# A change to a kernel

A Trainium2 kernel in raw Bass. Each change is traced through the code before it is run; then its result is given, and at the end why.

## The inputs

From the reference program:

~~~python
kernel_name = 'mk_xattn_ffn_d1_seqx_r4_57e658'
~~~

The reference program's inputs, by name, type and shape:

~~~text
x: float32 [4, 512, 256]
ctx_1024: float32 [4, 1601, 256]
L0_xattn_Wq: float32 [256, 256]
L0_xattn_bq: float32 [256]
L0_xattn_Wk: float32 [256, 256]
L0_xattn_bk: float32 [256]
L0_xattn_Wv: float32 [256, 256]
L0_xattn_bv: float32 [256]
L0_xattn_Wo: float32 [256, 256]
L0_xattn_bo: float32 [256]
L0_ffn_gate_w: float32 [8, 256]
L0_ffn_w_up: float32 [8, 768, 256]
L0_ffn_w_down: float32 [8, 256, 384]
L0_ffn_sg_gate: float32 [384, 256]
L0_ffn_sg_up: float32 [384, 256]
L0_ffn_sg_down: float32 [256, 384]
~~~

## The kernel

This version passes the check below. Parts that the changes do not touch are left out, as marked.

~~~python
from contextlib import ExitStack
import concourse.bass as bass
from concourse import mybir
P = 128
F32 = mybir.dt.float32
F32R = mybir.dt.float32r
BF16 = mybir.dt.bfloat16
I32 = mybir.dt.int32
ALU = mybir.AluOpType
ACT = mybir.ActivationFunctionType
AX = mybir.AxisListType
NUM_HEADS = 16
# ... lines 13 to 15 left out
DMA = 16
def build(nc, x, ctxT, wqT, bq, wkT, bk, wvT, bv, woT, bo, gwT, wupT, wdnT, sgT, suT, sdT, out):
    B, S, D = x.shape
    H = NUM_HEADS
    DK = D // H
    HG = P // 32
    NG = H // HG
    HH = P // DK
    C = D // P
    QT = S // P
    N = B * S
    T = N // P
    E = gwT.shape[1]
    HALF = sgT.shape[1]
    M = HALF // P
    TOP_K = 2
    NT = (TOP_K * N + E * (P - 1)) // P
    NT += 1 - NT % 2
    assert M == B - 1
    NJ = TOP_K * T
# ... lines 36 to 42 stand in the diff
    K_PART = (0, 1, 0, 1, 2, 0)
    ROWS = DK * len(Q_PART)
    PAIR_OF_ONES = 1.0 + 0x3F80 * 2.0 ** -23
    assert S == 512 and D == 256 and H == 2 * HH and ROWS == 96
    with ExitStack() as ctx:
        def sb(name, shape, dt=F32):
            return ctx.enter_context(nc.sbuf_tensor(name, shape, dt))
        def sem(name):
            return ctx.enter_context(nc.semaphore(name))
        xn_d = nc.dram_tensor("normed_rows", (N + P, D + WHO), F32, kind="Internal").ap()
        acc = [nc.dram_tensor(f"sum_rows{i}", (N + P, D), F32, kind="Internal").ap() for i in range(2)]
        A = ctx.enter_context(nc.psum_tensor("set_a", [P, 4, 512], F32))
        Bk = ctx.enter_context(nc.psum_tensor("set_b", [P, 4, 512], F32))
        pv_bank = Bk[:, 3, :]
        xs_all = sb("x_res", [P, T, D])
        with nc.sbuf_tensor("w_down", [P, M, E * D], F32) as wdn:
            pass
        wdn_lo = sb("w_down_lo", [P, M, E * D], F32R)
        wsg = sb("w_sg", [P, C, HALF])
        wsu = sb("w_su", [P, C, HALF])
        wsd = sb("w_sd", [P, M, D])
        gw = sb("gate_w", [P, C, 32])
        ident = sb("ident", [P, P])
        identb = sb("identb", [P, P], BF16)
        maskb = sb("maskb", [P, P], BF16)
        beforeb = sb("beforeb", [P, P], BF16)
# ... lines 69 to 73 left out
        stats = sb("stats", [P, T, 6])
        st_a = sb("st_a", [P, T])
        st_c = sb("st_c", [P, T])
        mean = sb("mean", [P, T])
        rstd = sb("rstd", [P, T])
        std = sb("std", [P, T])
# ... lines 80 to 85 left out
        with nc.sbuf_tensor("e_hT_hi", [P, 2, M, P], F32R) as e_hT_hi, \
                nc.sbuf_tensor("e_hT_lo", [P, 2, M, P], F32R) as e_hT_lo:
            pass
        moe = sb("moe", [P, MOE])
# ... lines 90 to 101 left out
        wdn_hi = sb("w_down_hi", [P, M, E * D], F32R)
# ... lines 103 to 112 left out
        pT_at = [sum(HG * (S - P * j) for j in range(k)) for k in range(QT + 1)]
        pT_all = part(pT_at[QT])
        pT = [pT_all[:, pT_at[k]:pT_at[k + 1]].rearrange("p (h q) -> p h q", h=HG) for k in range(QT)]
        qstack = part(2 * HH * S // 2).bitcast(BF16).rearrange("p (a h n) -> p a h n", a=2, h=HH)
        kstack = part(2 * HH * S // 2).bitcast(BF16).rearrange("p (a h n) -> p a h n", a=2, h=HH)
        val = part(2 * S).rearrange("p (a n) -> p a n", a=2)
        rem = part(2 * S).rearrange("p (a n) -> p a n", a=2)
        parts = part(2 * 3 * S // 2).bitcast(BF16).rearrange("p (a i n) -> p a i n", a=2, i=3)
# ... lines 121 to 123 left out
        mrows = part(S // 2).bitcast(BF16)
        vaug = part(QT * H * 32).rearrange("p (k h w) -> p k h w", k=QT, h=H)
        oT = part(NG * S).rearrange("p (g n) -> p g n", g=NG)
        attn = part(QT * D).rearrange("p (k d) -> p k d", k=QT)
        attnT = part(C * S).rearrange("p (c n) -> p c n", c=C)
        cV = part(C * S).rearrange("p (c n) -> p c n", c=C)
# ... lines 130 to 133 left out
        bv_bc = part(D)
        bo_bc = part(D)
        rc = part(QT * H).rearrange("p (k h) -> p k h", k=QT)
        bqc = part(2)
        bkc = part(2)
        zeros = part(D + WHO)
        xs = [attn, attnT.rearrange("p c (k d) -> p (c k) d", d=D)]
        parts_of(moe, MOE)
        xn2 = part(T * D).rearrange("p (t d) -> p t d", t=T)
        xn2T = part(C * N).rearrange("p (c n) -> p c n", c=C)
        sg = part(M * S).rearrange("p (m n) -> p m n", m=M)
        lgT = sg[:, 0, :]
        TE = T * E
        parts_of(moe, MOE)
        part(2 * 2 * M * P)
        e_sg = part(2 * HALF).rearrange("p (a d) -> p a d", a=2)
        e_h = part(2 * HALF).rearrange("p (a d) -> p a d", a=2)
        e_y = xn2T[:, 0, 0:2 * D].rearrange("p (a d) -> p a d", a=2)
        y_sum = [wup[:, i, 0:T * D].rearrange("p (t d) -> p t d", t=T) for i in range(2)]
        parts_of(router, ROUTER)
        def te():
            return part(TE).rearrange("p (t e) -> p t e", e=E)
        lg, io, io8, oh1, oh2, ra, rb, rslot = (te() for _ in range(8))
        selb = part(TE // 2).bitcast(BF16).rearrange("p (t e) -> p t e", e=E)
        m1, m2, i1, i2, dl, ex, sm = (part(T) for _ in range(7))
        k128 = part(E * T).rearrange("p (e k) -> p e k", e=E)
        upto = part(E * E).rearrange("p (a b) -> p a b", a=E)
        tot, tiles_of, ends, base = (part(E) for _ in range(4))
# ... lines 162 to 168 left out
        who = part(T * WHO).rearrange("p (t i) -> p t i", t=T)
# ... lines 170 to 189 left out
        rows_in = [sem(f"rows_in{g}") for g in range(NG)]
# ... lines 191 to 196 left out
        lt_full, lt_read, lg_read, logits_full, route, d_ready, ex_ready, sel_ready = (sem(n) for n in
            ("lt_full", "lt_read", "lg_read", "logits_full", "route", "d_ready", "ex_ready", "sel_ready"))
# ... lines 199 to 201 left out
        s_up, s_sg, s_h, s_y, s_yfree = (sem(n) for n in ("s_up", "s_sg", "s_h", "s_y", "s_yfree"))
# ... lines 203 to 206 left out
        y_in = [[sem(f"y_in{i}_{c}") for c in range(B)] for i in range(2)]
# ... lines 208 to 215 left out
        def heads_in_bank(k):
            return 1 if k < 2 else min(HG, 512 // (S - k * P))
        R_JOBS = [(k, h, heads_in_pair(k)) for k in range(QT - 1, -1, -1) for h in range(0, HG, heads_in_pair(k))]
        A_GRP = len(R_JOBS)
        A_PRO = 3 + 2 * A_GRP
        A_PER = NG * A_GRP + 2 + 2 + 1 + 1
        A_ALL = A_PRO + B * A_PER - 2 * A_GRP - 3
        S_JOBS = [(k, h, heads_in_bank(k)) for k in range(QT) for h in range(0, HG, heads_in_bank(k))]
        S_N = len(S_JOBS)
        B_SLOT = S_N + 1
        SLOT = [("R", 0), ("PV", 0), ("R", 1), ("PV", 1), ("R", 2),
                ("S", 0), ("R", 3), ("S", 1), ("R", 4), ("S", 2), ("S", 3), ("R", 5), ("S", 4), ("S", 5),
# ... lines 228 to 235 stand in the diff
        A_TILES = [range(i, min(i + 3, C * QT)) for i in range(0, C * QT, 3)]
        NA = len(A_TILES)
        LN_JOB, MAX_0 = (0, 1, 2, 3), B
        B_GRP0 = B + 1
        B_ATT = B_GRP0 + B_SLOT
        B_PER = NG * B_SLOT + NA
        B_LAST = B_ATT + B * B_PER - B_SLOT - 1 - NA
        B_LN2 = [B_LAST, B_LAST + C, B_LAST + 2 * C + NA, B_LAST + 3 * C + NA]
# ... lines 244 to 258 left out
        def _(sp):
# ... lines 260 to 262 left out
            def load_ctx(b, done):
                sp.dma_start(cT[:, :, b * S:(b + 1) * S],
                             ctxT[b].rearrange("(c p) n -> p c n", p=P)[:, :, 0:S]).then_inc(done, DMA)
# ... lines 266 to 275 left out
            def stack_part(g, u, a, part):
                half, mine = g // 2, slice(g % 2 * 64, g % 2 * 64 + 64)
                heads = slice(g % 2 * HG, g % 2 * HG + HG)
                dst, order = ((qstack, Q_PART), (kstack, K_PART))[a]
                sp.wait_ge((part1_ready, part2_ready, parts_ready)[part], 2 * u + a + 1)
                for j, part_of in enumerate(order):
# ... lines 282 to 299 left out
            def batch(b, final):
                n_b = B_ATT + b * B_PER
                if not final:
                    sp.wait_ge(a_full, A_PRO + b * A_PER - 1)
                    sp.dma_start(cV, ctxT[bass.ds(b + 1, 1)].rearrange("o (c p) n -> p (o c) n", p=P)[:, :, 0:S]
                                 ).then_inc(ld_cv, DMA)
                if not final:
                    stack(0, 2 * b + 2)
                if not final:
                    sp.wait_ge(b_full, n_b + B_SLOT)
                    stack(1, 2 * b + 2)
                if final:
                    sp.wait_ge(max_in, DMA * NG * B)
# ... lines 313 to 315 left out
                    for rows in acc:
                        sp.dma_start(rows[0:N].rearrange("(t p) d -> p t d", p=P),
                                     zeros[:, 0:D].rearrange("p (o d) -> p o d", o=1).to_broadcast([P, T, D])
                                     ).then_inc(acc_zeroed, DMA)
                else:
                    stack(2, 2 * b + 3)
                    sp.wait_ge(b_full, n_b + 3 * B_SLOT)
# ... lines 323 to 330 left out
            def rows_of(dram, b):
                return dram[b * S:(b + 1) * S, 0:D].rearrange("(k p) d -> p k d", p=P)
            for b in range(B - 1):
                sp.wait_ge(xs_ready, B + b + 1)
                sp.dma_start(rows_of(xn_d, b), xn2[:, b * QT:(b + 1) * QT, :]).then_inc(xn_stored, DMA)
            sp.wait_ge(a_free, A_ALL)
            sp.wait_ge(pad_rows, DMA)
            sp.wait_ge(acc_zeroed, 2 * DMA)
            for c in range(C):
                sp.dma_start(wup[:, c, :], wupT[c * P:(c + 1) * P]).then_inc(ld_up, DMA)
# ... lines 341 to 347 stand in the diff
            sp.wait_ge(stored, DMA * 2 * B)
        @block.gpsimd
        def _(pool):
            g = nc.gpsimd
            g.memset(ident[:], 0.0).then_inc(pads, 1)
            pool.wait_ge(pads, 1)
            g.affine_select(out=ident[:], in_=ident[:], compare_op=ALU.not_equal, fill=1.0, base=0,
                            pattern=[[-1, P]], channel_multiplier=1).then_inc(consts, 1)
            g.memset(identb[:], 0.0).then_inc(pads, 1)
            g.memset(maskb[:], 0.0).then_inc(pads, 1)
            g.memset(beforeb[:], 0.0).then_inc(pads, 1)
# ... lines 359 to 361 left out
            g.affine_select(out=identb[:], in_=identb[:], compare_op=ALU.not_equal, fill=1.0, base=0,
# ... lines 363 to 365 left out
            g.affine_select(out=beforeb[:], in_=beforeb[:], compare_op=ALU.is_ge, fill=1.0, base=0,
# ... lines 367 to 376 left out
            def add_bo(b):
                rows = xs_all[:, bass.ds(b * QT, QT), :]
                g.tensor_tensor(rows, rows, bo_bc.rearrange("p (o d) -> p o d", o=1).to_broadcast([P, QT, D]),
                                ALU.add).then_inc(bo_added, 1)
            def pool_turn(signal, count):
                pool.wait_ge(signal, count)
# ... lines 383 to 392 left out
            def mask_group(n, last=False, split=None):
                if split is not None:
                    remainders(split)
                for k in range(QT):
                    if k == 2 and split is not None:
                        part3(split)
# ... lines 399 to 409 left out
            with pool.Fori(0, B - 1) as b:
                for s in range(NG):
                    mask_group(B_ATT + b * B_PER + s * B_SLOT, split={0: 2 * b + 2, 2: 2 * b + 3}.get(s))
                    if s == 1:
                        add_bo(b)
            for s in range(NG - 1):
                mask_group(B_ATT + (B - 1) * B_PER + s * B_SLOT, last=s == NG - 2)
# ... lines 417 to 419 left out
            g.iota(io, [[0, T], [1, E]], base=0, channel_multiplier=0,
                   allow_small_or_imprecise_dtypes=True).then_inc(rconsts, 1)
            g.iota(io8, [[0, T], [1, E]], base=E, channel_multiplier=0,
                   allow_small_or_imprecise_dtypes=True).then_inc(rconsts, 1)
            g.iota(k128, [[0, E], [P, T]], base=0, channel_multiplier=0,
# ... lines 425 to 431 left out
            def count(dst, pattern, base, per_partition):
                g.iota(dst, pattern, base=base, channel_multiplier=per_partition,
                       allow_small_or_imprecise_dtypes=True).then_inc(rconsts, 1)
            count(io_slot, [[1, P]], 0, 0)
            count(io_tile, [[1, NT]], 0, 0)
            count(row_of, [[0, TOP_K], [P, T]], -N, 0)
            count(io_p, [[0, 1]], 0, 1)
            count(io_np, [[0, 1]], N, 1)
# ... lines 440 to 447 left out
            def add_rows(t):
                i = SUM_OF[t]
# ... lines 450 to 465 left out
        def _(pe):
            mm, tr = nc.tensor.matmul, nc.tensor.transpose
# ... lines 468 to 476 left out
            def rowmax_scores(g, j, n, par):
# ... lines 478 to 481 left out
                for i in range(heads):
                    h = g % 2 * HG + h0 + i
                    dst = pair(A, par)[:, i // in_bank, i % in_bank * w:(i % in_bank + 1) * w]
                    mm(dst, qstack[0:ROWS, g // 2, h, k * P:w], kstack[0:ROWS, g // 2, h, 0:w],
                       start=True, stop=False)
                    last = mm(dst[:, k * P:w], identb[:], maskb[:], start=False, stop=True)
                last.then_inc(a_full, 1)
            def maxima(n, par, g_count, first=False):
# ... lines 490 to 492 left out
                for k in range(QT):
                    last = mm(bank(par)[0:3 * HG, k * P:(k + 1) * P],
                              mparts[:, k].rearrange("p i h -> p (i h)"), identb[:], start=True, stop=True)
                last.then_inc(b_full, 1)
            def scoresT(g, j, n, par):
                pe.wait_ge(b_free, n - 2)
                k, h0, heads = S_JOBS[j]
                w = S - k * P
                for i in range(heads):
                    h = g % 2 * HG + h0 + i
                    last = mm(bank(par)[:, i * w:(i + 1) * w], kstack[0:ROWS + 3, g // 2, h, k * P:(k + 1) * P],
                              qstack[0:ROWS + 3, g // 2, h, k * P:S], start=True, stop=True)
                last.then_inc(b_full, 1)
            def probs_v(g, count, k):
                if k == 0:
                    pe.wait_ge(pv_free, count)
                pe.wait_ge(p_masked, count * QT + k + 1)
                for h in range(HG):
                    last = mm(pv_bank[32 * h:32 * h + 32, k * P:S], vaug[:, k, HG * g + h, :],
# ... lines 512 to 514 left out
            def project_v(n, par, b, src=cV, tiles=range(QT)):
                if tiles[0] == 0:
                    pe.wait_ge(a_free, n - 1)
                    if src is cV:
                        pe.wait_ge(ld_cv, DMA * b)
                for k in tiles:
                    for c in range(C):
                        last = mm(pair(A, par)[:, k // 2, (k % 2) * D:(k % 2 + 1) * D],
                                  src[:, c, k * P:(k + 1) * P], wv[:, c, :], start=c == 0, stop=c == C - 1)
                if tiles[-1] == QT - 1:
                    last.then_inc(a_full, 1)
            def project(par, a, half, b):
                w, src = ((wq, xnT), (wk, cT))[a]
                for c in range(C):
# ... lines 529 to 538 stand in the diff
            pe.wait_ge(ld_k, 2 * DMA)
            project(0, 1, 0, 0)
            pe.wait_ge(b_free, 1)
            pe.wait_ge(ld_q, 3 * DMA)
            project(0, 0, 0, 0).then_inc(a_full, 1)
            project(1, 1, 1, 0)
            project(1, 0, 1, 0).then_inc(a_full, 1)
            pe.wait_ge(ld_v, DMA * 2)
            project_v(2, 2, 0, cT)
# ... lines 548 to 558 left out
            def slot(g, count, n_b, par_b, rows=None, projection=None, wait_rows=None, order=SLOT):
                at = 0
                if projection:
                    projection(*rows)
                    at = 1
                if wait_rows:
                    pe.wait_ge(*wait_rows)
                for kind, j in order:
                    if kind == "R" and rows:
                        rowmax_scores((g + 1) % NG, j, rows[0] + at + j, rows[1] + at + j)
                    elif kind == "PV":
                        probs_v((g - 1) % NG, count - 1, j)
                    elif kind == "S":
                        if j == 0 and order is FIRST:
                            pe.wait_ge(b_free, B_GRP0)
                        if j == 0:
# ... lines 575 to 580 stand in the diff
            pe.wait_ge(ld_ctx, DMA * (B - 1))
            pe.wait_ge(ld_o, DMA * 2)
            pe.wait_ge(a_free, A_PRO)
            def ln2_transposes(b):
                pe.wait_ge(xs_ready, B + b + 1)
                for c in range(C):
                    n = B_LN2[b] + c
                    pe.wait_ge(b_free, n - 2)
                    for j in range(QT):
                        last = tr(bank(n)[:, j * P:(j + 1) * P], xn2[:, b * QT + j, c * P:(c + 1) * P], ident[:])
                    last.then_inc(b_full, 1)
            def logits(b):
# ... lines 593 to 595 left out
                dst = pv_bank[:, b * P:(b + 1) * P] if b < B - 1 else A[:, 3, 0:P]
                for c in range(C):
                    for j in range(QT):
                        last = mm(dst[32 * j:32 * j + 32, :], gw[:, c, :],
                                  xn2T[:, c, b * S + j * P:b * S + (j + 1) * P], start=c == 0, stop=c == C - 1,
                                  tile_position=(0, 32 * j))
                return last
            def logits_t(b):
                return tr(A[:, 2, b * P:(b + 1) * P], lgT[:, b * P:(b + 1) * P], ident[:])
            def batch(b, final):
                n_a, par_a = A_PRO + b * A_PER, A_PRO
                n_b, par_b = B_ATT + b * B_PER, B_ATT
                count = b * NG
                def next_half(half):
                    def projection(n, par):
                        pe.wait_ge(a_free, n - 1)
                        project(par, 0, half, b + 1)
                        project(par, 1, half, b + 1).then_inc(a_full, 1)
                    return None if final else projection
                for g in range(1, NG):
                    wait_rows = ((rows_in[g + 1], DMA * 12 * (b + 1)) if g + 1 < NG else
# ... lines 617 to 623 stand in the diff
                        n_b, par_b = n_b + 1, par_b + 1
                    n_b, par_b = n_b + S_N, par_b + S_N
                if final:
                    for k in range(QT):
                        probs_v(NG - 1, count + NG - 1, k)
                    ln2_transposes(0)
                    n_b, par_b = n_b + C, par_b + C
                else:
                    slot(0, count + NG, n_b, par_b, (n_a, par_a), wait_rows=(rows_in[1], DMA * 12 * (b + 2)))
                    n_a, par_a = n_a + A_GRP, par_a + A_GRP
                    n_b, par_b = n_b + B_SLOT, par_b + B_SLOT
                pe.wait_ge(pv_free, count + NG)
                for i in range(2):
                    pe.wait_ge(a_free, n_a - 1)
                    for k in range(2):
                        for g in range(NG):
                            q = 2 * i + k
                            last = tr(pair(A, par_a)[:, k, g * P:(g + 1) * P], oT[:, g, q * P:(q + 1) * P], ident[:])
                    last.then_inc(a_full, 1)
                    n_a, par_a = n_a + 1, par_a + 1
                if not final:
                    project_v(n_a, par_a, b + 1, tiles=range(QT - 1))
                else:
                    ln2_transposes(1)
                    n_b, par_b = n_b + C, par_b + C
                pe.wait_ge(a_free, n_a)
                for tiles in A_TILES:
                    pe.wait_ge(b_free, n_b - 2)
                    for i, ck in enumerate(tiles):
                        c, k = divmod(ck, QT)
                        last = tr(bank(par_b)[:, i * P:(i + 1) * P], attn[:, k, c * P:(c + 1) * P], ident[:])
                    last.then_inc(b_full, 1)
                    n_b, par_b = n_b + 1, par_b + 1
                if final:
# ... lines 658 to 662 left out
                pe.wait_ge(b_free, n_b)
                for k in range(QT):
                    for c in range(C):
                        last = mm(pair(A, par_a)[:, k // 2, (k % 2) * D:(k % 2 + 1) * D],
                                  attnT[:, c, k * P:(k + 1) * P], wo[:, c, :], start=c == 0, stop=c == C - 1)
                last.then_inc(a_full, 1)
                if not final:
# ... lines 670 to 673 left out
            gu = [(A[:, 0, :], A[:, 1, :]), (A[:, 2, :], A[:, 3, :])]
            def shared_up(b, lo=0, hi=M):
                for m in range(lo, hi):
                    n = b * M + m
                    if n > 1:
                        pe.wait_ge(s_h, n - 1)
                    for w, dst in zip((wsg, wsu), gu[n % 2]):
                        for c in range(C):
                            last = mm(dst, w[:, c, m * P:(m + 1) * P], xn2T[:, c, bass.ds(b * S, S)],
                                      start=c == 0, stop=c == C - 1)
                    last.then_inc(s_up, 1)
            def shared_down(b):
                pe.wait_ge(s_yfree, b + 1)
                for m in range(M):
                    pe.wait_ge(s_h, b * M + m + 1)
                    for j in range(QT):
                        last = mm(Bk[:, 2 + j // 2, (j % 2) * D:(j % 2 + 1) * D], sg[:, m, j * P:(j + 1) * P],
                                  wsd[:, m, :], start=m == 0 and j % 2 == 0, stop=m == M - 1,
# ... lines 692 to 708 left out
            mm(rank, beforeb[:], selb, start=True, stop=False, skip_group_check=True)
            for s in range(1, T):
                mm(rank[:, s:T, :], onesb[:], selb[:, 0:T - s, :], start=False, stop=s == T - 1,
                   skip_group_check=True)
            for t in range(T):
                last = mm(Bk[:, 3, 0:E], onesb[:], selb[:, t, :], start=t == 0, stop=t == T - 1)
# ... lines 715 to 720 left out
            for j in range(NJ):
                last = mm(Bk[:, 0, 0:NCOL * NT], at_slot[:, j, :],
# ... lines 723 to 735 left out
            def up(t, a, e):
                pe.wait_ge(e_xTr, t + 1)
                for i in range(2):
                    for c in range(C):
                        cols = bass.ds(e * (2 * HALF) + i * HALF, HALF)
                        dst = A[:, 2 * a + i, 0:HALF]
                        mm(dst, e_xT_hi[:, a, c, :], wup_hi[:, c, cols], start=c == 0, stop=False)
                        mm(dst, e_xT_hi[:, a, c, :], wup_lo[:, c, cols], start=False, stop=False)
                        last = mm(dst, e_xT_lo[:, a, c, :], wup_hi[:, c, cols], start=False, stop=c == C - 1)
                last.then_inc(e_up, 1)
            def hidden_t(t, a, first=False):
# ... lines 747 to 749 left out
                for m in range(M):
                    last = tr(Bk[:, 1, m * P:(m + 1) * P], e_h[:, a, m * P:(m + 1) * P], ident[:])
                last.then_inc(e_ht, 1)
            def down(t, a, e):
# ... lines 754 to 757 left out
                for m in range(M):
                    mm(dst, e_hT_hi[:, a, m, :], wdn_hi[:, m, cols], start=m == 0, stop=False)
                    mm(dst, e_hT_hi[:, a, m, :], wdn_lo[:, m, cols], start=False, stop=False)
                    last = mm(dst, e_hT_lo[:, a, m, :], wdn_hi[:, m, cols], start=False, stop=m == M - 1)
# ... lines 762 to 770 left out
            pe.wait_ge(s_h, (B - 1) * M)
# ... lines 772 to 778 left out
            def slot(t, a, x, filled, more=True):
                e_down = expert(t - 3)
                if more:
                    rows_t(t + 1, 1 - a, x, filled)
                hidden_t(t - 2, a)
                e_up = expert(t)
                down(t - 3, 1 - a, e_down)
                up(t, a, e_up)
            pe.wait_ge(dn_lo, 2 * M)
            LOOPS = (NT - 4) // NX
            with pe.Fori(0, LOOPS) as i:
                for j in range(NX):
                    slot(NX * i + 3 + j, (3 + j) % 2, j, i + 2)
            for t in range(3 + NX * LOOPS, NT):
                slot(t, t % 2, (t + 1) % NX, (t + 1) // NX + 1, t + 1 < NT)
            e_last = [expert(t) for t in range(NT - 3, NT)]
            hidden_t(NT - 2, (NT - 2) % 2)
            down(NT - 3, (NT - 3) % 2, e_last[0])
            hidden_t(NT - 1, (NT - 1) % 2)
            down(NT - 2, (NT - 2) % 2, e_last[1])
            down(NT - 1, (NT - 1) % 2, e_last[2])
# ... lines 800 to 804 left out
        def _(act):
# ... lines 806 to 810 left out
            def part1(u, n, moved=None):
                if moved is not None:
                    groups, count = moved
                    for g in groups:
                        act.wait_ge(rows_in[g], DMA * 12 * count)
# ... lines 816 to 822 left out
            def ln_copy(b):
                act.wait_ge(b_full, LN_JOB[b] + 1)
                copy(xnT[:, :, b * S:(b + 1) * S], Bk[:, 0:C, :]).then_inc(b_free, 1)
            def stack_part(g, a, part):
                mine, heads = slice(g * 64, g * 64 + 64), slice(g * HG, g * HG + HG)
                dst, order = ((qstack, Q_PART), (kstack, K_PART))[a]
                act.wait_ge((part1_ready, part2_ready, parts_ready)[part], a + 1)
                for j, part_of in enumerate(order):
# ... lines 831 to 847 left out
            deviations(1, QT, T)
            for part in range(3):
                stack_part(1, 1, part)
            ln_copy(1)
            nc.scalar.activation(credit[:, 2:3], ident[:, 0:1], ACT.Exp)
            ln_copy(2)
            part1(1, 1, ((0, 1), 1))
            ln_copy(3)
            max_rows(MAX_0, B + 2, 0)
            part2(1)
            def down_hi(i):
# ... lines 859 to 865 stand in the diff
                    if rows is not None and j == MAX_AT:
                        max_rows(n, par, rows)
                        n, par = n + 1, par + 1
                    act.wait_ge(b_full, n + 1)
                    nc.scalar.activation(pT[k][:, h:h + heads, :], bank(par)[:, 0:heads * (S - k * P)],
                                         ACT.Exp).then_inc(b_free, 1)
# ... lines 872 to 879 stand in the diff
                    n = B_LN2[b] + c
                    act.wait_ge(b_full, n + 1)
                    copy(xn2T[:, c, b * S:(b + 1) * S], bank(n)).then_inc(b_free, 1)
            def p_v(g, count):
                act.wait_ge(pv_full, count + 1)
                copy(oT[:, g, :], pv_bank).then_inc(pv_free, 1)
            def batch(b, final):
# ... lines 887 to 900 stand in the diff
                    ln2_copies(0)
                    ln2_copies(1)
                    n, par = n + 2 * C, par + 2 * C
                else:
                    n, par = exps(n, par, (NG - 1, count + NG - 1), 1)
                for tiles in A_TILES:
                    act.wait_ge(b_full, n + 1)
                    w = len(tiles) * P
                    copy(attnT.rearrange("p c n -> p (c n)")[:, tiles[0] * P:tiles[0] * P + w],
                         bank(par)[:, 0:w]).then_inc(b_free, 1)
                    n, par = n + 1, par + 1
            exps(B_GRP0, B_GRP0, None, 1)
            with act.Fori(0, B - 1) as b:
                batch(b, False)
            batch(B - 1, True)
            def logits_copy(i, cols, src):
                act.wait_ge(lt_full, i + 1)
                copy(lgT[:, cols], src).then_inc(lt_read, 1)
# ... lines 919 to 924 stand in the diff
            ln2_copies(3)
# ... lines 926 to 939 stand in the diff
            for m in range(M):
                shared_silu(1, m)
            act.wait_ge(lists_ready, 1)
            act.wait_ge(who_stored, DMA)
            hi_parts(range(EARLY, EARLY + 1))
            shared_silu(2, 0)
            hi_parts(range(EARLY + 1, EARLY + 2))
            shared_silu(2, 1)
# ... lines 948 to 952 left out
            def silu(t, a):
                act.wait_ge(e_up, t + 1)
                nc.scalar.activation(e_sg[:, a, :], A[:, 2 * a, 0:HALF], ACT.Silu).then_inc(e_sgr, 1)
            def hidden_t(t, a):
                act.wait_ge(e_ht, t + 1)
                copy(e_hT_hi[:, a], Bk[:, 1, 0:M * P].rearrange("p (c n) -> p c n", c=M)).then_inc(e_hThi, 1)
            rows_t(0, 0)
            shared_silu(2, 2)
# ... lines 961 to 967 left out
            def slot(t, a):
                rows_t(t + 1, 1 - a)
                hidden_t(t - 2, a)
                silu(t, a)
            with act.Fori(0, (NT - 5) // 2) as i:
                for j in range(2):
                    slot(2 * i + 3 + j, (3 + j) % 2)
            slot(NT - 2, (NT - 2) % 2)
# ... lines 976 to 979 left out
            for m in range(M):
                shared_silu(3, m)
            o_t = out.rearrange("b (k p) d -> p (b k) d", p=P)
            for c in range(2 * B):
# ... lines 984 to 987 left out
                two = slice(2 * c, 2 * c + 2)
                nc.scalar.dma_start(o_t[:, two, :], xs_all[:, two, :]).then_inc(stored, DMA)
        @block.vector
        def _(dve):
            v = nc.vector
            def moments(i, lo, hi, seen):
# ... lines 994 to 1000 left out
                v.scalar_tensor_tensor(out=a, in0=a, scalar=0.25, in1=a, op0=ALU.mult,
                                       op1=ALU.mult).then_inc(ln_step, 1)
                v.tensor_scalar(mean_, mean_, 0.5, None, ALU.mult).then_inc(mean_done, 1)
                v.tensor_scalar(c, c, 1.0 / D, EPS, ALU.mult, ALU.add).then_inc(mean_done, 1)
# ... lines 1005 to 1010 left out
            def normalised(b, dst):
                for j in range(QT):
                    t = b * QT + j
                    last = v.tensor_scalar(dst(j), xs_all[:, bass.ds(t, 1), :], mean[:, bass.ds(t, 1)],
                                           rstd[:, bass.ds(t, 1)], ALU.subtract, ALU.mult)
# ... lines 1016 to 1020 left out
            def values(n, half, par):
                dve.wait_ge(a_full, n + 1)
                for a, (bias, scale) in enumerate(((bqc, SCALE), (bkc, 1.0))):
                    last = v.tensor_scalar(val[:, a, :], pair(A, par)[:, a, :], bias[:, half:half + 1], scale,
                                           ALU.add, ALU.mult)
# ... lines 1026 to 1045 left out
            moments(1, QT, T, T)
            def add_v(n, par):
                dve.wait_ge(a_full, n + 1)
                vv = pair(A, par).rearrange("p a (k h i) -> p (a k) h i", k=2, h=H)
# ... lines 1050 to 1059 left out
            def rowmax(j, n, par):
                k, h, heads = R_JOBS[j]
                dve.wait_ge(a_full, n + 1)
                if k:
                    src = pair(A, par)[:, :, 0:heads // 2 * (k + 1) * P].rearrange("p a (h n) -> p a h n",
                                                                                 h=heads // 2)
                    dst = mneg[:, k, h:h + heads].rearrange("p (a h) -> p a h", a=2)
                else:
                    src = pair(A, par)[:, 0, :].rearrange("p (h n) -> p h n", h=HG)
# ... lines 1069 to 1089 left out
            def batch(b, final):
                n, par = A_PRO + b * A_PER, A_PRO
                for g in range(1, NG + 1):
                    splits = g in (1, 3) and not final
                    if final and g >= NG - 1:
# ... lines 1095 to 1101 left out
                    max_parts(n, b * NG + g + 2)
                if final:
                    for i in range(2 * M):
                        down_lo(i)
                    moments(2, 0, T - QT, 2 * T - QT)
                    normalised(0, ln2_row(0)).then_inc(xs_ready, 1)
                    normalised(1, ln2_row(1)).then_inc(xs_ready, 1)
                for i in range(2):
                    dve.wait_ge(a_full, n + 1)
                    o = pair(A, par).rearrange("p k (h w) -> p k h w", w=32)
# ... lines 1112 to 1114 left out
                    v.tensor_tensor(attn[:, 2 * i:2 * i + 2, :].rearrange("p k (h i) -> p k h i", h=H),
                                    o[:, :, :, 0:DK],
                                    rci.rearrange("p k (h o) -> p k h o", o=1).to_broadcast([P, 2, H, DK]),
                                    ALU.mult).then_inc(a_free, 1)
                    n, par = n + 1, par + 1
                if not final:
                    add_v(n, par)
                    n, par = n + 1, par + 1
                if final:
# ... lines 1124 to 1126 left out
                rows = xs_all[:, bass.ds(b * QT, QT), :]
                v.tensor_tensor(rows, pair(A, par).rearrange("p a (k d) -> p (a k) d", k=2), rows,
                                ALU.add).then_inc(a_free, 1)
                dve.wait_ge(a_free, n + 1)
                for j in range(QT):
                    v.bn_stats(stats[:, bass.ds(b * QT + j, 1), :],
                               xs_all[:, bass.ds(b * QT + j, 1), :]).then_inc(st_done, 1)
            def ln2_row(b):
                return lambda j: xn2[:, b * QT + j:b * QT + j + 1, 0:D]
            with dve.Fori(0, B - 1) as b:
                batch(b, False)
# ... lines 1138 to 1143 stand in the diff
                ins.then_inc(route, 1)
                dve.wait_ge(route, steps[0])
            def over_e(col):
                return col.rearrange("p (t o) -> p t o", o=1).to_broadcast([P, T, E])
            dve.wait_ge(logits_full, 1)
# ... lines 1149 to 1158 stand in the diff
                v.tensor_tensor(rows, Bk[:, 2:4, :].rearrange("p a (k d) -> p (a k) d", k=2), rows,
                                ALU.add).then_inc(s_yfree, 1)
            link(v.tensor_reduce(m1, lg, AX.X, ALU.max))
            link(v.tensor_tensor(ra, lg, over_e(m1), ALU.is_equal))
            link(v.scalar_tensor_tensor(out=ra, in0=ra, scalar=-float(E), in1=io8, op0=ALU.mult, op1=ALU.add))
            link(v.tensor_reduce(i1, ra, AX.X, ALU.min))
            link(v.tensor_tensor(oh1, io, over_e(i1), ALU.is_equal))
            link(v.scalar_tensor_tensor(out=rb, in0=oh1, scalar=LOWEST, in1=lg, op0=ALU.mult, op1=ALU.add))
            link(v.tensor_reduce(m2, rb, AX.X, ALU.max))
            link(v.tensor_tensor(ra, rb, over_e(m2), ALU.is_equal))
            link(v.scalar_tensor_tensor(out=ra, in0=ra, scalar=-float(E), in1=io8, op0=ALU.mult, op1=ALU.add))
            link(v.tensor_reduce(i2, ra, AX.X, ALU.min))
            link(v.tensor_tensor(oh2, io, over_e(i2), ALU.is_equal))
            v.tensor_tensor(dl, m2, m1, ALU.subtract).then_inc(d_ready, 1)
            v.tensor_tensor(selb, oh1, oh2, ALU.add).then_inc(sel_ready, 1)
            for k, i_k in enumerate((i1, i2)):
                v.tensor_copy(who[:, :, TOP_K + k:TOP_K + k + 1], i_k.rearrange("p (t o) -> p t o", o=1))
            dve.wait_ge(ex_ready, 1)
            link(v.tensor_scalar(sm, ex, 1.0, None, ALU.add))
            v.reciprocal(who[:, :, 0:1], sm.rearrange("p (t o) -> p t o", o=1)).then_inc(who_ready, 1)
# ... lines 1179 to 1185 stand in the diff
            link(v.tensor_tensor(k128, tot.rearrange("p (e o) -> p e o", o=1).to_broadcast([P, E, T]), k128,
                                 ALU.is_gt))
            link(v.tensor_reduce(tiles_of, k128, AX.X, ALU.add))
            link(v.tensor_tensor(ee, tiles_of.rearrange("p (o e) -> p o e", o=1).to_broadcast([P, E, E]), upto,
                                 ALU.mult))
            link(v.tensor_reduce(ends, ee, AX.X, ALU.add))
            link(v.tensor_tensor(base, ends, tiles_of, ALU.subtract))
            v.scalar_tensor_tensor(
                out=rslot, in0=base.rearrange("p (o e) -> p o e", o=1).to_broadcast([P, T, E]), scalar=float(P),
                in1=Bk[:, 2, 0:TE].rearrange("p (t e) -> p t e", e=E), op0=ALU.mult, op1=ALU.add
# ... lines 1196 to 1199 left out
            link(v.tensor_reduce(tnum, tcmp, AX.X, ALU.add))
            link(v.tensor_scalar(expert_f[:], tnum, float(E - 1), None, ALU.min))
            v.tensor_copy(expert_of[:], expert_f[:]).then_inc(experts_known, 1)
            for k, oh in enumerate((oh1, oh2)):
                link(v.tensor_tensor(oh, oh, rslot, ALU.mult))
                link(v.tensor_reduce(slotf[:, k, :], oh, AX.X, ALU.add))
            shared_h(0, 1)
            link(v.tensor_scalar(slot_hi, slotf, 1.0 / P, -0.5 + 0.5 / P, ALU.mult, ALU.add))
# ... lines 1208 to 1219 stand in the diff
                for j in js:
                    k, t = divmod(j, T)
                    last = v.tensor_scalar(at_slot[:, j, :], io_slot, slot_lo[:, k, t:t + 1], None, ALU.is_equal)
                return last
            def lo_part(i):
                dve.wait_ge(up_hi, i + 1)
                v.tensor_tensor(piece(wup_lo, i), piece(wup, i), piece(wup_hi, i), ALU.subtract).then_inc(up_lo, 1)
            hot_slots(range(0, T))
            shared_y(0)
            hot_slots(range(T, T + T // 2))
            shared_h(1, 0)
            hot_slots(range(T + T // 2, NJ)).then_inc(hot_built, 1)
            shared_h(1, 1)
            lo_part(0)
            shared_h(1, 2)
# ... lines 1235 to 1242 left out
            shared_h(2, 0)
            lo_part(3)
            lo_part(EARLY)
            shared_h(2, 1)
# ... lines 1247 to 1250 left out
            def weights(t, x, first=False):
# ... lines 1252 to 1254 left out
                v.scalar_tensor_tensor(out=both, in0=e_x[:, x, D + TOP_K:D + WHO], scalar=expert_f[:, bass.ds(t, 1)],
                                       in1=e_x[:, x, D:D + TOP_K], op0=ALU.is_equal, op1=ALU.mult).then_inc(e_w2, 1)
                dve.wait_ge(e_w2, t + 1)
                v.tensor_reduce(weight_of[:, bass.ds(t, 1)], both, AX.X, ALU.add).then_inc(e_wr, 1)
            def hidden(t, a):
                dve.wait_ge(e_sgr, t + 1)
                v.tensor_tensor(e_h[:, a, :], A[:, 2 * a + 1, 0:HALF], e_sg[:, a, :], ALU.mult).then_inc(e_hr, 1)
            def hidden_lo(t, a):
                dve.wait_ge(e_hThi, t + 1)
                v.tensor_tensor(e_hT_lo[:, a], Bk[:, 1, 0:M * P].rearrange("p (c n) -> p c n", c=M),
                                e_hT_hi[:, a], ALU.subtract).then_inc(e_hTr, 1)
            def result(t, a, free=None):
                if free is not None:
                    dve.wait_ge(*free)
                dve.wait_ge(e_yf, t + 1)
                v.tensor_scalar(e_y[:, a, :], Bk[:, 2, 0:D], weight_of[:, bass.ds(t, 1)], None,
                                ALU.mult).then_inc(e_yr, 1)
            def freed(t):
                i = SUM_OF[t - 2]
# ... lines 1274 to 1277 left out
            shared_h(2, 2)
# ... lines 1279 to 1291 left out
            def slot(t, a, x, free):
                rows_lo(t + 1, 1 - a)
                weights(t + 1, x)
                hidden_lo(t - 2, a)
                result(t - 3, 1 - a, free)
                hidden(t, a)
            for t in range(3, 5):
                slot(t, t % 2, (t + 1) % NX, None)
            LOOPS = (NT - 7) // NX
            with dve.Fori(0, LOOPS) as i:
                for j in range(NX):
                    slot(NX * i + 5 + j, (5 + j) % 2, (6 + j) % NX, (added[j % 2], DMA * (2 * i + j // 2 + 1)))
            for t in range(5 + NX * LOOPS, NT - 1):
                slot(t, t % 2, (t + 1) % NX, freed(t - 3))
            hidden_lo(NT - 3, (NT - 3) % 2)
            result(NT - 4, (NT - 4) % 2, freed(NT - 4))
            hidden(NT - 1, (NT - 1) % 2)
            hidden_lo(NT - 2, (NT - 2) % 2)
            result(NT - 3, (NT - 3) % 2, freed(NT - 3))
            hidden_lo(NT - 1, (NT - 1) % 2)
            result(NT - 2, (NT - 2) % 2, freed(NT - 2))
            result(NT - 1, (NT - 1) % 2, freed(NT - 1))
            def add_sum(i, at, ready):
                dve.wait_ge(*ready)
# ... lines 1316 to 1326 stand in the diff
                rows = xs_all[:, (B - 1) * QT + 2 * i:(B - 1) * QT + 2 * i + 2, :]
                v.tensor_tensor(rows, Bk[:, 2 + i, :].rearrange("p (k d) -> p k d", k=2), rows,
                                ALU.add).then_inc(s_yfree, 1)
def kernel(x, ctx_1024, L0_xattn_Wq, L0_xattn_bq, L0_xattn_Wk, L0_xattn_bk, L0_xattn_Wv, L0_xattn_bv,
           L0_xattn_Wo, L0_xattn_bo, L0_ffn_gate_w, L0_ffn_w_up, L0_ffn_w_down, L0_ffn_sg_gate,
           L0_ffn_sg_up, L0_ffn_sg_down):
    import numpy as np
    import concourse.bacc as bacc
# ... lines 1335 to 1354 left out
    aps = {k: nc.dram_tensor(f"in_{k}", a.shape, mybir.dt.from_np(a.dtype), kind="ExternalInput").ap()
           for k, a in arrays.items()}
    out = nc.dram_tensor("out", x.shape, mybir.dt.from_np(np.dtype(x.dtype)), kind="ExternalOutput").ap()
# ... lines 1358 to 1360 left out
~~~

## The check

Each version is built for the chip and then run in the instruction-level simulator with its race detector on. The run must end, and the outputs must be finite and agree with the reference within bounds. A version can fail by a data race, a semaphore race, a deadlock, NaN or inf, wrong values, a read of memory that it has not written, or a refusal by the build. The simulator fills memory that was never written with NaN and refuses most reads of bytes that still belong to an earlier tile. The race detector takes semaphore waits and drains, with what follows from them, as order. Queue order serves between TensorE's matmuls and transposes, except in the row-tile case below; on another engine it does not order a compute instruction's write after an earlier compute instruction's read, whatever the distance. It also counts as data races, when nothing orders them, two engines on one PSUM bank and 32-partition quadrant, reads included; two matmuls from different row tiles of one tiling mode into one bank and quadrant; and two Pool instructions in which different Q7 cores both read or both write the same 16 partitions, the cores being counted from each operand's start partition. A wait on an engine's compute instruction covers its earlier compute instructions. Most reads of SBUF or PSUM bytes last written under another tensor's name are refused, padding included.

## Change 1, to the kernel above

~~~diff
--- before.py
+++ after.py
@@ -36,7 +36,7 @@
     NCOL = 2
     NX = 4
     WHO = 2 * TOP_K
-    SUM_OF = [t % 2 for t in range(NT - 1)] + [1]
+    SUM_OF = [t % 2 for t in range(NT)]
     SUMS = [[SUM_OF[:t].count(i) for t in range(NT + 1)] for i in range(2)]
     SCALE = float(DK) ** -0.5
     Q_PART = (0, 0, 1, 1, 0, 2)
@@ -228,8 +228,12 @@
                 ("S", 6), ("S", 7), ("PV", 2), ("PV", 3), ("S", 8), ("MAX", 0), ("S", 9), ("S", 10)]
         assert A_ALL % 2 == 0
         MAX_AT = 9
-        FIRST = [("R", 0), ("R", 1), ("R", 2), ("S", 0), ("R", 3), ("S", 1), ("R", 4), ("S", 2), ("R", 5)]
+        FIRST = [("R", 0), ("BUSY", 14), ("R", 1), ("BUSY", 22), ("R", 2), ("S", 0), ("R", 3), ("S", 1), ("R", 4), ("S", 2), ("R", 5)]
         FIRST += [(kind, n) for kind, n in SLOT if kind == "MAX" or kind == "S" and n > 2]
+        LAST = [("PV", 0), ("PV", 1), ("BUSY", 14), ("S", 0), ("S", 1), ("S", 2)]
+        for j, turns in ((3, 4), (4, 5), (5, 4), (6, 4), (7, 4)):
+            LAST += [("BUSY", turns), ("S", j)]
+        LAST += [("PV", 2), ("PV", 3), ("S", 8), ("BUSY", 4), ("S", 9), ("BUSY", 8), ("S", 10)]
         for order in (SLOT, FIRST):
             assert [n for kind, n in order if kind == "R"] == list(range(A_GRP))
             assert [n for kind, n in order if kind == "S"] == list(range(S_N))
@@ -341,7 +345,7 @@
             sp.wait_ge(who_ready, TOP_K)
             sp.dma_start(xn_d[0:N, D:D + WHO].rearrange("(t p) i -> p t i", p=P), who).then_inc(who_stored, DMA)
             sp.wait_ge(e_up, NT)
-            for i in range(2):
+            for i in (1, 0):
                 sp.wait_ge(added[i], DMA * SUMS[i][NT])
                 for b in range(B):
                     sp.dma_start(y_sum[i][:, b * QT:(b + 1) * QT, :], rows_of(acc[i], b)).then_inc(y_in[i][b], DMA)
@@ -529,10 +533,12 @@
                     last = mm(pair(A, par)[:, a, :], w[:, c, half * P:(half + 1) * P],
                               src[:, c, bass.ds(b * S, S)], start=c == 0, stop=c == C - 1)
                 return last
+            def busy(where, turns):
+                for _ in range(turns):
+                    mm(where, identb[:], beforeb[:], start=True, stop=True)
             def keep_busy(turns):
                 with pe.Fori(0, turns):
-                    for _ in range(8):
-                        mm(pv_bank[:, 0:P], identb[:], beforeb[:], start=True, stop=True)
+                    busy(pv_bank[:, 0:P], 8)
             pe.wait_ge(consts, 4)
             keep_busy(8)
             ln_transposes(0)
@@ -575,6 +581,8 @@
                             pe.wait_ge(max_in, DMA * (count + 1))
                         skip = 1 if rows and j >= MAX_AT else 0
                         scoresT(g, j, n_b + j + skip, par_b + j + skip)
+                    elif kind == "BUSY":
+                        busy(pv_bank[:, 0:P] if order is FIRST else A[:, 3, 0:P], j)
                     elif kind == "MAX" and rows:
                         maxima(n_b + MAX_AT, par_b + MAX_AT, count + 2)
             slot(0, 0, B_GRP0, B_GRP0, (3 + A_GRP, 3 + A_GRP), wait_rows=(rows_in[1], DMA * 12), order=FIRST)
@@ -617,7 +625,8 @@
                                  (rows_in[0], DMA * 12 * (b + 2)) if not final else None)
                     projection = next_half(g // 2) if g != 2 else None
                     rows = None if final and g == 3 else (n_a, par_a)
-                    slot(g, count + g, n_b, par_b, rows, projection, wait_rows)
+                    slot(g, count + g, n_b, par_b, rows, projection, wait_rows,
+                         LAST if final and g == NG - 1 else SLOT)
                     if rows is not None:
                         jobs = A_GRP + (projection is not None)
                         n_a, par_a = n_a + jobs, par_a + jobs
@@ -859,7 +868,7 @@
                 if i == 0:
                     act.wait_ge(ld_dn, DMA * M)
                 copy(down_piece(wdn_hi, i), down_piece(wdn, i)).then_inc(dn_hi, 1)
-            def exps(n, par, pv=None, rows=None, split=None, down={}):
+            def exps(n, par, pv=None, rows=None, split=None):
                 for j, (k, h, heads) in enumerate(S_JOBS):
                     if pv and j == MAX_AT:
                         p_v(*pv)
@@ -872,8 +881,6 @@
                     n, par = n + 1, par + 1
                     if split is not None and (k, h + heads) == (1, HG):
                         part2(split)
-                    if j in down:
-                        down_hi(down[j])
                 return n, par
             def ln2_copies(b):
                 for c in range(C):
@@ -887,14 +894,16 @@
                 n, par = B_ATT + b * B_PER, B_ATT
                 n_a = A_PRO + b * A_PER
                 count = b * NG
+                if final:
+                    for i in range(2 * M):
+                        down_hi(i)
                 for g in range(1, NG):
                     u = None
                     if g != 2 and not final:
                         u, job = (2 * b + 2, n_a) if g == 1 else (2 * b + 3, n_a + 2 * A_GRP + 1)
                         part1(u, job, ((2, 3), b + 1) if g == 1 else ((0, 1), b + 2))
                     n, par = exps(n, par, (g - 1, count + g - 1),
-                                  None if final and g == NG - 1 else (g + 1) % NG, u,
-                                  {3: 2 * g - 2, 7: 2 * g - 1} if final else {})
+                                  None if final and g == NG - 1 else (g + 1) % NG, u)
                 if final:
                     deviations(2, 0, T - QT)
                     p_v(NG - 1, count + NG - 1)
@@ -919,6 +928,11 @@
             ln2_copies(2)
             logits_copy(0, slice(0, S - P), pv_bank[:, 0:S - P])
             deviations(3, T - QT, T)
+            gate = [A[:, 0, :], A[:, 2, :]]
+            def shared_silu(b, m):
+                act.wait_ge(s_up, b * M + m + 1)
+                nc.scalar.activation(sg[:, m, :], gate[(b * M + m) % 2], ACT.Silu).then_inc(s_sg, 1)
+            shared_silu(0, 0)
             act.wait_ge(xs_ready, 2 * B)
             nc.scalar.dma_start(xn_d[(B - 1) * S:N, 0:D].rearrange("(k p) d -> p k d", p=P),
                                 xn2[:, (B - 1) * QT:T, :]).then_inc(xn_stored, DMA)
@@ -926,14 +940,10 @@
             logits_copy(1, slice(S - P, S), A[:, 3, 0:P])
             act.wait_ge(d_ready, 1)
             nc.scalar.activation(ex, dl, ACT.Exp).then_inc(ex_ready, 1)
-            gate = [A[:, 0, :], A[:, 2, :]]
-            def shared_silu(b, m):
-                act.wait_ge(s_up, b * M + m + 1)
-                nc.scalar.activation(sg[:, m, :], gate[(b * M + m) % 2], ACT.Silu).then_inc(s_sg, 1)
             def hi_parts(pieces):
                 for i in pieces:
                     copy(piece(wup_hi, i), piece(wup, i)).then_inc(up_hi, 1)
-            for m in range(M):
+            for m in range(1, M):
                 shared_silu(0, m)
             act.wait_ge(ld_up, DMA * C)
             hi_parts(range(0, EARLY))
@@ -1138,6 +1148,11 @@
             batch(B - 1, True)
             moments(3, T - QT, T, 2 * T)
             normalised(3, ln2_row(3)).then_inc(xs_ready, 1)
+            def shared_h(b, m):
+                dve.wait_ge(s_sg, b * M + m + 1)
+                up_ = (A[:, 1, :], A[:, 3, :])[(b * M + m) % 2]
+                v.tensor_tensor(sg[:, m, :], up_, sg[:, m, :], ALU.mult).then_inc(s_h, 1)
+            shared_h(0, 0)
             steps = [0]
             def link(ins):
                 steps[0] += 1
@@ -1149,10 +1164,6 @@
             dve.wait_ge(rconsts, 11)
             v.tensor_copy(lg, A[:, 2, :].rearrange("p (t w) -> p t w", w=32)[:, :, 0:E]).then_inc(lg_read, 1)
             dve.wait_ge(lg_read, 1)
-            def shared_h(b, m):
-                dve.wait_ge(s_sg, b * M + m + 1)
-                up_ = (A[:, 1, :], A[:, 3, :])[(b * M + m) % 2]
-                v.tensor_tensor(sg[:, m, :], up_, sg[:, m, :], ALU.mult).then_inc(s_h, 1)
             def shared_y(b):
                 dve.wait_ge(s_y, b + 1)
                 rows = xs_all[:, bass.ds(b * QT, QT), :]
@@ -1179,7 +1190,6 @@
             dve.wait_ge(who_ready, 1)
             v.tensor_tensor(who[:, :, 1:2], ex.rearrange("p (t o) -> p t o", o=1), who[:, :, 0:1],
                             ALU.mult).then_inc(who_ready, 1)
-            shared_h(0, 0)
             dve.wait_ge(rank_full, 1)
             v.tensor_copy(tot, Bk[:, 3, 0:E]).then_inc(rank_read, 1)
             dve.wait_ge(rank_read, 1)
@@ -1208,12 +1218,12 @@
             link(v.scalar_tensor_tensor(out=slot_lo, in0=slot_hi, scalar=-float(P), in1=slotf,
                                         op0=ALU.mult, op1=ALU.add))
             v.tensor_scalar(own_lo, slot_lo, -1.0, io_p, ALU.mult, ALU.add)
+            shared_h(0, 2)
             def per_row(col):
                 return col.rearrange("p k (t o) -> p (k t) o", o=1).to_broadcast([P, NJ, NT])
             link(v.tensor_tensor(in_tile, per_row(slot_hi),
                                  io_tile.rearrange("p (o t) -> p o t", o=1).to_broadcast([P, NJ, NT]),
                                  ALU.is_equal))
-            shared_h(0, 2)
             v.tensor_tensor(at_tile[:, :, 0, :], in_tile, per_row(row_of), ALU.mult)
             v.tensor_tensor(at_tile[:, :, 1, :], in_tile, per_row(own_lo), ALU.mult)
             def hot_slots(js):
@@ -1316,11 +1326,11 @@
                 v.tensor_tensor(xs_all[:, at, :], xs_all[:, at, :], y_sum[i][:, at, :], ALU.add).then_inc(y_added, 1)
             for m in range(M):
                 shared_h(3, m)
-                add_sum(0, slice(m * QT, (m + 1) * QT), (y_in[0][m], DMA))
-            add_sum(0, slice(T - QT, T), (y_in[0][B - 1], DMA))
+                add_sum(1, slice(m * QT, (m + 1) * QT), (y_in[1][m], DMA))
+            add_sum(1, slice(T - QT, T), (y_in[1][B - 1], DMA))
             for c in range(2 * B):
                 dve.wait_ge(y_added, c // 2 + 1)
-                add_sum(1, slice(2 * c, 2 * c + 2), (y_in[1][c // 2], DMA))
+                add_sum(0, slice(2 * c, 2 * c + 2), (y_in[0][c // 2], DMA))
             dve.wait_ge(s_y, B)
             for i in range(2):
                 dve.wait_ge(y_added, B + 2 * (B - 1) + i + 1)
~~~

### Trace

1. Hunks in order, with what each alters.
   - `SUM_OF`: the last tile goes to `acc[0]`, which changes `SUMS` and `added`.
   - `FIRST` gains BUSY turns and `LAST` is new (PE order).
   - sp reads `acc[1]` before `acc[0]`.
   - `busy` is split out of `keep_busy`.
   - `slot` gets a BUSY branch, into `pv_bank` or `A[:, 3, 0:P]`, and final g = 3 uses `LAST`.
   - `exps` loses `down`; ACT now runs every `down_hi(i)` at the start of the final batch (`wdn`, `wdn_hi`, `dn_hi`).
   - ACT moves `shared_silu(0, 0)` ahead of the `xs_ready` wait (`sg[:, 0, :]`, `A[:, 0, :]`, `s_up`, `s_sg`).
   - DVE moves `shared_h(0, 0)` ahead of the router (`sg`, `s_h`), and `shared_h(0, 2)` a little earlier.
   - The final sums take `y_sum[1]` first, then `y_sum[0]`.

2. `SUM_OF`. With E = 8, for example, N = 2048 gives (4096 + 1016) // 128 = 39 tiles, which is odd. Tile 38 moves from sum 1 to sum 0, so the totals become 20 for sum 0 and 19 for sum 1. sp waits `DMA * SUMS[i][NT]`, computed from the same list. `freed(NT - 1)` uses `SUM_OF[36]` = 0 both before and after. The body of `add_rows` is left out; its printed index is `SUM_OF[t]`. Nothing printed disagrees.

3. Final sums. Each `add_sum` waits on its own `y_in[i][..]`. `y_added` still gets 4 increments and then 8, and the pair waits `c // 2 + 1` still cover the earlier add to the same rows. Swapping i on both sp and DVE is consistent.

4. BUSY in `FIRST`. It writes `pv_bank` with `identb` and `beforeb`, which were covered by `pe.wait_ge(consts, 4)`. `FIRST` has no PV, so no accumulation is open in that bank. `p_v` reads it after `pv_full` of a later slot, and `logits_copy(0, ...)` after `lt_full`; `ln_copy` reads `Bk[:, 0:C]`, banks 0 and 1. No printed access meets it.

5. BUSY in `LAST`. Could `A[:, 3]` still be being read by a DVE `rowmax` of group 3? In slot g = 2 the R jobs fill A, and that slot also runs `maxima(..., count + 2)`, whose operand `mparts` DVE makes in `max_parts` after those rowmaxes. The wait inside `maxima` is left out, but the operand is a true dependence on DVE, and a wait on a DVE instruction covers the earlier ones. Every S job keeps its place behind the PV of its k: S0-3 after PV0, S4-7 after PV1, S8-9 after PV2, S10 after PV3. `LAST` has all 11 S jobs in order, so `n_b + S_N` holds.

6. `down_hi` at the start of the final batch. Could `ld_dn` be issued only later by sp? The printed sp final path runs straight to `sp.wait_ge(max_in, DMA * NG * B)`, which needs `max_rows` from a later ACT turn. In the version that passes, ACT already waited on `ld_dn` at g = 1, before that point, so the load cannot sit behind it. No cycle appears. Whether `wdn_hi` shares bytes with an older buffer is not printed.

7. `shared_silu(0, 0)`. It writes `sg[:, m, :]` with m = 0, columns 0:512. The allocation lines read `sg = part(M * S)` and `lgT = sg[:, 0, :]`. So the silu output and the transposed logits are the same bytes. Was the old order safe? There the silu came after `act.wait_ge(d_ready, 1)`. `d_ready` follows `m2` and `m1`, which follow `lg`, copied from `A[:, 2, :]`, which PE's `logits_t` filled from `lgT`. Thus every use of `lgT` was finished before the silu.

8. The new ACT order is `logits_copy(0, ...)` into `lgT[:, 0:384]`, `deviations(3)`, `shared_silu(0, 0)` into `sg[:, 0, 0:512]`, wait `xs_ready`, `ln2_copies(3)`, `logits_copy(1, ...)` into `lgT[:, 384:512]`, wait `d_ready`. The wait that protected `lgT` is now behind the silu. Can `s_up >= 1` stand in for it? `shared_up` reads `xn2T` and weights only; it says nothing about ACT's second copy, which is later in ACT's own stream.

9. DVE side. `shared_h(0, 0)` waits `s_sg >= 1`, then reads and writes `sg[:, 0, :]` in place. ACT's `logits_copy(1)` waits only `lt_full >= 2`, which PE raises after the logits of batch 3. Those need `xn2T` from `ln2_copies(3)`, and so DVE's `normalised(3)`, which stands before `shared_h(0, 0)` on DVE. No printed link orders `shared_h(0, 0)` against `logits_copy(1)`: both touch columns 384:512, and both write. That is a data race between two engines in SBUF.

10. The PE reads too. `logits_t(b)` reads `lgT[:, b * P:(b + 1) * P]` for b = 0 to 3. Block 3 must follow `logits_copy(1)`, and so comes after the silu on ACT; DVE's in-place product on the same columns is not ordered with that read. Blocks 0 to 2 hold silu or product data unless their transposes came before; the placement is left out. Even without a detector, columns 384:512 of hidden block 0 would be replaced by logits or the logits by the product, so values would be wrong.

11. Could it hang first? If PE issued `shared_up(0, 0, 1)` behind the last `logits_t`, ACT at `s_up >= 1` and PE, waiting on `b_free` in `logits(B - 1)` for ACT's later `ln2_copies(3)`, would block each other. The call sits in left-out lines. The bank choice suggests an early call: m = 0 uses A banks 0 and 1 while logits use banks 2 and 3. The `lo, hi` arguments agree.

12. `shared_h(0, 2)` moves past one link only and touches `sg[:, 2, :]`; it waits `s_sg >= 3`, which ACT raises after `d_ready`. It closes.

13. Weighing. The aliasing of `lgT` with `sg[:, 0, :]` is printed, and the guarding `d_ready` wait no longer stands before the write. The unordered pair `shared_h(0, 0)` and `logits_copy(1)` is present on every schedule that gets that far. A hang depends on an unseen line, and wrong values would follow behind the race report. The forecast is a data race.

Verdict before the run: it fails with a data race (chance of passing: 6 in 100).

### Result

The version failed with a data race.

~~~text
RaceCondition: Single-core race (core 0)
WRITE(moe) without proper synchronization with prior op READ(moe) which is PE instruction #1568, but this WRITE is only synchronized with PE instructions through #1567.
Prior Instruction I-2351 :  PE Matmult wait:S[lt_read]>=1 out=[dt.float32@set_a_set+1024:[[2048, 128], [1, 128]]] in=[dt.float32@ident_set:[[128, 128], [1, 128]], dt.float32@moe_set+8192:[[9984, 128], [1, 128]]] start_tensor_calc=True stop_tensor_calc=True is_transpose=True tile_size=(128, 128) tile_position=(0, 0) 
Current Instruction I-4287 : ACT Activation wait:S[s_up]>=1 out=[dt.float32@moe_set+8192:[[9984, 128], [1, 512]]] in=[dt.float32@set_a_set:[[2048, 128], [1, 512]], 0, 1, 0] func=ActivationFunctionType.Silu  update:S[s_sg]++1
~~~

## Trying a fix

Steps 7 to 10 found this: `lgT` is `sg[:, 0, :]`. I-4287 is `shared_silu(0, 0)`, writing `moe_set+8192` after `s_up` >= 1; that orders it only through PE #1567. I-2351, `logits_t(0)`, is #1568 and reads the same bytes. A repair needs `lgT` in a block whose silu still follows `d_ready`.

~~~diff
--- before.py
+++ after.py
@@ -143,5 +143,5 @@
         xn2T = part(C * N).rearrange("p (c n) -> p c n", c=C)
         sg = part(M * S).rearrange("p (m n) -> p m n", m=M)
-        lgT = sg[:, 0, :]
+        lgT = sg[:, M - 1, :]
         TE = T * E
         parts_of(moe, MOE)
~~~

Block 2 of `sg` is first written as hidden data by `shared_silu(0, 2)`, which stays behind `d_ready`, hence behind the reads of `lgT`. The early silu and product keep block 0 alone. No space is added. The risk is an earlier tensor in the bytes of block 2, whose last readers must precede `logits_copy(0, ...)`; its layout is not printed. All other accesses name `lgT` or `sg`, so a pass is likely. Chance of passing: 84 in 100.

The patched version passed the check.

The run confirms that with the logits in block 2 of `sg` the check passes; the patched version was not run on a chip. The patch cures the fault: the early silu and product no longer touch the bytes of `lgT`, and it gives up no part of the change. "A repair needs `lgT` in a block whose silu still follows `d_ready`" is too narrow: a buffer of its own outside `moe` would also separate the bytes. The bytes' earlier tenant is not printed, but the run raised nothing there.

## Why change 1 failed

The rule that decides is the check's statement that semaphore waits, with what follows from them, make order between engines. Before the change `act.wait_ge(d_ready, 1)` supplied it, since `d_ready` follows `lg`, which DVE copies from the transposes' output.

A chip's result could be wrong too (not run): the Trainium skill's architecture page says engines run in parallel, ordered only through semaphores, and calls unsynced concurrent access to the same memory a real hazard.

The trace in hindsight. Step 7 decided it: "the silu output and the transposed logits are the same bytes", with the old guard named as `d_ready`.

Step 13 ranked another pair first, `shared_h(0, 0)` against `logits_copy(1)`. The message names the silu's write against `logits_t(0)`, which step 10 left open because the transposes' placement is in left-out lines. The order of the two PE numbers settles that placement: the work behind `s_up` precedes the transpose, so the hang of step 11, resting on unseen lines, does not arise there.

The pair of step 13 is not confirmed by the message. The patched version lacks it, since `shared_h(0, 0)` no longer touches `lgT`.

To carry over. When an instruction is hoisted above a semaphore wait on its queue, look up every alias of the bytes it reads or writes. Check that each conflicting access through an alias, earlier or later, read or write, is still ordered with it by the remaining waits and what follows from them, or by another order that the check accepts.
